# A change to a kernel

A Trainium2 kernel in raw Bass. Each change is traced through the code before it is run; then its result is given, and at the end why.

## The inputs

From the reference program:

~~~python
kernel_name = 'mk_audio_tower_d1_tok_audfeat768_r4_3a4d3a'
~~~

The reference program's inputs, by name, type and shape:

~~~text
x: float32 [8, 750, 192]
L0_tok_w_dw: float32 [192, 1, 7]
L0_tok_b_dw: float32 [192]
L0_tok_w_pw: float32 [192, 192, 1]
L0_tok_b_pw: float32 [192]
L0_tok_gamma: float32 [192]
L0_tok_beta: float32 [192]
L0_attn_w_qkv: float32 [192, 768]
L0_attn_temp: float32 [12, 1]
L0_attn_w_out: float32 [768, 192]
L0_attn_b_out: float32 [192]
L0_ffn_g1: float32 [192]
L0_ffn_b1: float32 [192]
L0_ffn_g2: float32 [192]
L0_ffn_b2: float32 [192]
L0_ffn_Wr: float32 [192]
L0_ffn_br: float32 []
L0_ffn_Wq: float32 [192, 192]
L0_ffn_bq: float32 [192]
L0_ffn_Wk: float32 [192, 192]
L0_ffn_bk: float32 [192]
L0_ffn_Wv: float32 [192, 192]
L0_ffn_bv: float32 [192]
L0_ffn_Wo: float32 [192, 192]
L0_ffn_bo: float32 [192]
L0_ffn_Wm: float32 [192, 192]
L0_ffn_bm: float32 [192]
L0_ffn_W1: float32 [192, 768]
L0_ffn_bf1: float32 [768]
L0_ffn_W2: float32 [768, 192]
L0_ffn_bf2: float32 [192]
~~~

## The kernel

This version passes the check below. Parts that the changes do not touch are left out, as marked.

~~~python
import concourse.bass as bass
from concourse import mybir
from contextlib import ExitStack
B, S, D, K = 8, 750, 192, 7
N = S // 2
P, T = 125, 3
C, CT = 96, 2
H1, IT = 12, 6
KF = N // 2 + 1
KL = D // 2 + 1
DV = D + 2
NE = N + 1
SEL = int(round(0.15 * N))
Q = 64
EPS = 1e-5
class Signal:
    def __init__(self, sem, per_batch):
        self.sem, self.per_batch = sem, per_batch
    def of(self, b, j=None):
        return self.sem, b * self.per_batch + (self.per_batch if j is None else j)
    def before(self, b, j=None):
        j = self.per_batch if j is None else j
        return self.sem, b * self.per_batch + (j - self.per_batch)
def audio_tower(nc, dram, out):
    fp32, bf16, fp32r = mybir.dt.float32, mybir.dt.bfloat16, mybir.dt.float32r
    ALU, ACT, AX = mybir.AluOpType, mybir.ActivationFunctionType, mybir.AxisListType
    with ExitStack() as ctx:
        def sb(name, shape, dt=fp32):
            return ctx.enter_context(nc.sbuf_tensor(name, shape, dt))
        def signal(name, per_batch=1):
            return Signal(ctx.enter_context(nc.semaphore(name)), per_batch)
# ... lines 32 to 43 left out
        w_out = sb("w_out_sb", [128, IT, D])
        w_k = sb("w_k_sb", [C, 2, CT, D], fp32r)
        b_k = sb("b_k_sb", [C, CT])
        w_v = sb("w_v_sb", [C + 1, 2, CT, DV], fp32r)
        w_q = sb("w_q_sb", [C + 1, CT, D])
        w_o = sb("w_o_sb", [C + 1, CT, D])
        w_m = sb("w_m_sb", [C + 1, CT, D])
        w_mp = sb("w_mp", [C + 1, 2, CT, D], fp32r)
        q_mask = sb("q_mask_sb", [C, 2])
        parity = sb("parity_sb", [C, 2])
        pair = sb("pair_sb", [128, 32])
        fold = sb("fold_sb", [128, Q])
        later = sb("later_sb", [P, P])
        slot = sb("slot_sb", [Q, 1])
        w_1 = sb("w_1_sb", [C, 2, CT, IT * 128], fp32r)
        b_1 = sb("b_1_sb", [128, IT])
        w_2 = sb("w_2_sb", [128, 2, IT, D], fp32r)
        half3 = sb("half3", [P, 2, T])
        ones = sb("ones", [P, C])
        ones_bf = sb("ones_bf", [P, Q], bf16)
        res = sb("res", [P, T, D])
        res_q = sb("res_q", [P, T, D])
        zed = sb("zed", [P, T, D])
        n2T = sb("n2T", [C, 2, CT, NE], fp32r)
        dw = sb("dw", [C + 1, CT, S])
        even = sb("even", [P, T, D])
        pooled_h = sb("pooled_h", [P, T, D])
        scratch = sb("scratch", [128, 2, CT * NE])
        fc = scratch[0:C, 0].rearrange("c (t n) -> c t n", n=NE)
        fs = scratch[0:C, 1].rearrange("c (t n) -> c t n", n=NE)
        sines = even[:, :, 0:KL]
        xh = even
        xhT = sb("xhT", [C, 2, CT, NE], fp32r)
        def norm_buffers(n):
            return (sb(f"st{n}", [P, T, 6]), sb(f"ag{n}", [P, T, 2]), sb(f"ve{n}", [P, T]), sb(f"rs{n}", [P, T]),
                    sb(f"gate{n}", [1, 1]))
# ... lines 80 to 105 left out
        pl_s = sb("pl_s", [1, 1])
        pl_r = sb("pl_r", [1, 1])
        pl_row = sb("pl_row", [1, D])
        pl = sb("pl", [C, CT])
        nsT = sb("nsT", [C + 1, CT, Q])
        msel = sb("msel", [Q, D])
        qb = sb("qb", [C, CT, 2, Q])
        nmax = sb("nmax", [128, IT])
        psum_p = sb("psum_p", [128, IT])
        rsum_p = sb("rsum_p", [128, IT])
        probs = sb("probs", [128, IT, NE])
        head_sel32 = probs[:, :, 0:128]
        w_2_32 = probs[:, :, 128:128 + D]
        w_k32 = kT[:].rearrange("c t n -> c (t n)")[:, 0:CT * D].rearrange("c (t d) -> c t d", d=D)
        w_v32 = v[0:C + 1].rearrange("c t n -> c (t n)")[:, 0:CT * (D + 1)].rearrange("c (t d) -> c t d", d=D + 1)
        probsT = sb("probsT", [P, IT, T, 128])
        spreader = sb("spreader", [128, IT, 32])
        cx0 = sb("cx0", [C, CT, Q])
        cx1 = sb("cx1", [C, CT, Q])
        cxT = sb("cxT", [C + 1, CT, Q])
        att = sb("att", [Q, D])
        w_qkv32 = probsT[0:C].rearrange("c j t q -> c (j t q)")[:, 0:CT * IT * 128].rearrange("c (t i) -> c t i", t=CT)
        n2 = sb("n2", [P, T, D])
        h2 = sb("h2", [P, T, D])
        table_hint = sb("table_hint", [1, 1])
        gelu = sb("gelu", [128, 3, NE])
        gelu_high = sb("gelu_high", [128, IT, NE], fp32r)
        gelu_low = sb("gelu_low", [128, IT, NE], fp32r)
        res_f = sb("res_f", [P, T, D])
        y_out = res_f
        xb = ctx.enter_context(nc.psum_tensor("xb", [128, 2, 512], fp32))
        yb = ctx.enter_context(nc.psum_tensor("yb", [128, 2, 512], fp32))
        zb = ctx.enter_context(nc.psum_tensor("zb", [128, 4, 512], fp32))
        taps_in = signal("taps_in", 16)
        first_in = signal("first_in", 16)
        x_ready = signal("x_ready", 16)
        dft_in = signal("dft_in", 16)
        norm_in = signal("norm_in", 16)
        qkv_in = signal("qkv_in", 16)
        head_in = signal("head_in", 16)
        rest_in = signal("rest_in", 16)
        w_1_in = signal("w_1_in", 16)
        consts = signal("consts")
# ... lines 149 to 180 left out
        q_ready, qb_done = signal("q_ready"), signal("qb_done")
        ms_ready, ms_done = signal("ms_ready"), signal("ms_done")
        ql_ready, qmax_done, prob_done = signal("ql_ready", CT), signal("qmax_done", IT), signal("prob_done", IT)
        prT_ready, prT_done = signal("prT_ready", IT), signal("prT_done", IT)
        pv_ready, rsum_done, spreader_done = signal("pv_ready"), signal("rsum_done"), signal("spreader_done")
        rsT_ready, cx0_done, cx1_done, cxT_done = signal("rsT_ready"), signal("cx0_done"), signal("cx1_done"), signal("cxT_done")
        ao_ready, att_done = signal("ao_ready"), signal("att_done")
        mix_ready, h2_done = signal("mix_ready", 2), signal("h2_done", 2)
        hz_done, h12_done = signal("hz_done"), signal("h12_done")
        bn5, ag5, ve5, rs5 = signal("bn5"), signal("ag5"), signal("ve5"), signal("rs5")
        n2t_done, n2_done = signal("n2t_done", T), signal("n2_done", T)
        n2T_ready, n2T_high, n2T_done = signal("n2T_ready"), signal("n2T_high"), signal("n2T_done")
        gelu_high_done, gelu_low_done = signal("gelu_high_done", IT), signal("gelu_low_done", IT)
        w1_ready, gelu_done = signal("w1_ready", IT), signal("gelu_done", IT)
        w2_ready, y_done, stored = signal("w2_ready", 2), signal("y_done", 2), signal("stored", 16)
        block = ctx.enter_context(nc.Block())
        def tok(t):
            return slice(P * t, P * (t + 1))
        def chan(c):
            return slice(C * c, C * (c + 1))
        def pieces(dst, name, cols=slice(None)):
            dst = dst if isinstance(dst, bass.AP) else dst[:]
            n = dst.shape[0]
            cut = n - n % 16
            src = dram[name]
            return [(dst[r0:r1, cols], src[r0:r1, cols]) for r0, r1 in ((0, cut), (cut, n)) if r1 > r0]
        firsts = pieces(w_pw, "w_pw") + pieces(dw[C:C + 1, 0, :], "ones_row")
        dfts = pieces(dft_n, "dft_n") + pieces(dft_d, "dft_d")
        norms = pieces(ident, "ident") + pieces(rows, "rows", slice(0, 2))
        qkvs = pieces(w_qkv32, "w_qkv")
        heads = (pieces(head_mask, "head_mask") + pieces(temp, "temp") + pieces(head_sel32, "head_sel") + pieces(low_rows, "low_rows")
                 + pieces(rows, "rows", slice(2, 8)))
        rests = [x for dst, name in (
            (w_out, "w_out"), (w_k32, "w_k"), (w_v32, "w_v"), (w_m, "w_m"), (w_2_32, "w_2"), (w_q, "w_q"), (w_o, "w_o"),
            (b_k, "b_k"), (q_mask, "q_mask"), (parity, "parity"), (pair, "pair"), (fold, "fold"), (later, "later"), (slot, "slot"), (b_1, "b_1"),
            (nsT[C:C + 1, 0, :], "ones_q"), (cxT[C:C + 1, 0, :], "ones_q2")) for x in pieces(dst, name)]
        MEMSETS, WEIGHTS = 5, 6
        SPLIT = MEMSETS + 2 * WEIGHTS
        FILLS, SELECTORS = 5, 6
        FIRST, DFT, NORM, QKV, HEAD, REST = (16 * len(x) for x in (firsts, dfts, norms, qkvs, heads, rests))
        def pipeline(eng, step):
            step(0, None, None, 1)
            step(1, 0, None, 2)
            step(2, 1, 0, 3)
            with eng.Fori(3, B - 1) as i:
                step(i, i - 1, i - 2, i + 1)
            step(B - 1, B - 2, B - 3, None)
            step(None, B - 1, B - 2, None)
            step(None, None, B - 1, None)
        def frames(t):
            return xb[0:P, t] if t < 2 else zb[0:P, 3]
        def score_bank(j):
            return (zb[:, 0], zb[:, 1], yb[:, 0], yb[:, 1], zb[:, 0], zb[:, 1])[j]
        def first(b):
            return isinstance(b, int) and b == 0
        @block.sync
        def _(sp):
# ... lines 238 to 245 left out
            for dst, src in qkvs:
                sp.dma_start(dst, src).then_inc(qkv_in.sem, 16)
            for dst, src in heads:
                sp.dma_start(dst, src).then_inc(head_in.sem, 16)
            def load(b):
                sp.wait_ge(*dw_done.before(b))
                sp.dma_start(x_in[:], dram["x"][b]).then_inc(x_ready.sem, 16)
            load(1)
            for dst, src in rests:
                sp.dma_start(dst, src).then_inc(rest_in.sem, 16)
            sp.wait_ge(split.sem, MEMSETS + 2)
            sp.dma_start(w_qkv32, dram["w_1"]).then_inc(w_1_in.sem, 16)
            def store(b):
                done, ring = y_done.of(b)[1], stored.before(b)[1]
                if not first(b):
                    done, ring = (v if isinstance(v, int) else sp.snap(v) for v in (done, ring))
                    sp.wait_ge(stored.sem, ring)
                sp.wait_ge(y_done.sem, done)
                sp.wait_ge(first_in.sem, FIRST)
                sp.dma_start(out[b].rearrange("(t p) d -> p t d", p=P), y_out[:]).then_inc(stored.sem, 16)
# ... lines 266 to 277 left out
        def _(dve):
            dve.memset(ones[:], 1.0).then_inc(consts.sem, 1)
            dve.memset(ones_bf[:], 1.0).then_inc(consts.sem, 1)
            dve.memset(nr[:, :, D + 1:D + 2], 1.0).then_inc(consts.sem, 1)
            dve.memset(w_s[:, :, N:NE], 1.0).then_inc(consts.sem, 1)
            dve.wait_ge(taps_in.sem, 16)
            def stats(src, buffers, bn):
                for t in range(T):
                    ins = dve.bn_stats(buffers[0][:, t, :], src[:, t, :])
                ins.then_inc(bn.sem, 1)
            def aggregate(b, buffers, bn, ag):
                dve.wait_ge(*bn.of(b))
                dve.memset(buffers[4][:], 0.0)
                for t in range(T):
                    ins = dve.bn_aggr(buffers[1][:, t, :], buffers[0][:, t, :])
                ins.then_inc(ag.sem, 1)
                dve.wait_ge(*ag.of(b))
            def plus_eps(buffers, ve):
                dve.tensor_scalar(buffers[2][:], buffers[1][:, :, 1], EPS, None, ALU.add).then_inc(ve.sem, 1)
# ... lines 297 to 329 left out
            def pool_pairs(b):
                if not first(b):
                    dve.wait_ge(*fa_ready.before(b))
                for t in range(T):
                    dve.wait_ge(*relu_done.of(b, t + 1))
                    src = frames(t)
                    dve.scalar_tensor_tensor(out=pooled_h[:, t, :], in0=src[:, D:2 * D], scalar=0.0, in1=even[:, t, :],
                                             op0=ALU.max, op1=ALU.max).then_inc(pool_done.sem, 1)
# ... lines 338 to 350 left out
            def spectrum_center(b):
                aggregate(b, ln1, bn1, ag1)
                plus_eps(ln1, ve1)
                for t in range(T):
                    dve.scalar_tensor_tensor(out=res[:, t, :], in0=res[:, t, :], scalar=ln1[1][:, t, 0:1], in1=rows[:, 0, :],
                                             op0=ALU.subtract, op1=ALU.mult).then_inc(lnt_done.sem, 1)
            def spectrum_norm(b):
                dve.wait_ge(*rs1.of(b))
                dve.wait_ge(*lnt_done.of(b))
                for t in range(T):
                    dve.scalar_tensor_tensor(out=res[:, t, :], in0=res[:, t, :], scalar=ln1[3][:, t:t + 1], in1=rows[:, 1, :],
                                             op0=ALU.mult, op1=ALU.add).then_inc(h0_done.sem, 1)
                dve.wait_ge(*h0_done.of(b))
                stats(res, ln2, bn2)
                aggregate(b, ln2, bn2, ag2)
                plus_eps(ln2, ve2)
            def second_norm(b):
                dve.wait_ge(*rs2.of(b))
                if not first(b):
                    dve.wait_ge(*xhT_ready.before(b))
                for t in range(T):
                    dve.tensor_scalar(xh[:, t, :], res[:, t, :], ln2[1][:, t, 0:1], ln2[3][:, t:t + 1],
                                      ALU.subtract, ALU.mult).then_inc(xh_done.sem, 1)
            def front_input(b):
                for c in range(CT):
                    dve.wait_ge(*xhT_high.of(b, c + 1))
                    dve.tensor_tensor(xhT[:, 1, c, 0:N], xb[0:C, c, 0:N], xhT[:, 0, c, 0:N], ALU.subtract).then_inc(xhT_done.sem, 1)
            def token_norms(b):
                if first(b):
# ... lines 380 to 388 left out
            def token_max(b):
                dve.wait_ge(*lg_ready.of(b))
                dve.tensor_reduce(lgm[:, 0:1], xb[:, 0, 0:N], AX.X, ALU.max, negate=True).then_inc(lmax_done.sem, 1)
            def token_softmax(b):
# ... lines 393 to 397 left out
                dve.wait_ge(*pi_steps.of(b, 2))
                dve.reciprocal(pi[:, N:NE], lgm[:, 3:4]).then_inc(pi_steps.sem, 1)
                dve.wait_ge(*pi_steps.of(b, 4))
                dve.tensor_copy(pi_high[:], pi[:]).then_inc(pi_steps.sem, 1)
# ... lines 402 to 404 left out
                dve.scalar_tensor_tensor(out=pi_parts[:], in0=pi_high[:], scalar=low_rows[:], in1=pi[:],
                                         op0=ALU.mult, op1=ALU.add).then_inc(pi_low_done.sem, 1)
            def token_products(b, j0, j1):
                for j in range(j0, j1):
                    dve.wait_ge(*pib_ready.of(b, j + 1))
                    dve.tensor_tensor(u[:, j, :], w_s[:, j, :], xb[:, j % 2, 0:NE], ALU.mult).then_inc(u_done.sem, 1)
                    if j > 0:
                        dots_of(b, j - 1)
                if j1 == IT:
                    dots_of(b, IT - 1)
            def dots_of(b, j):
                dve.wait_ge(*u_done.of(b, j + 1))
                dve.tensor_tensor_reduce(out=junk[:, j % 2, 0:N], in0=u[:, j, 0:N], in1=w_s[:, j, 0:N], scale=1.0, scalar=0.0,
                                         op0=ALU.mult, op1=ALU.add, accum_out=dots[:, j:j + 1]).then_inc(dots_done.sem, 1)
            def scaled_weights(b):
                if first(b):
                    dve.wait_ge(rest_in.sem, REST)
                dve.wait_ge(*dots_done.of(b))
                dve.tensor_tensor(natt[:], dots[:], u[:, :, N], ALU.mult).then_inc(att_steps.sem, 1)
# ... lines 424 to 430 left out
            def third_norm(b):
# ... lines 432 to 444 left out
                for t in range(T):
                    dve.scalar_tensor_tensor(out=nr[:, t, 0:D], in0=res[:, t, :], scalar=ln3[1][:, t, 0:1], in1=rows[:, 3, :],
                                             op0=ALU.subtract, op1=ALU.mult).then_inc(nrt_done.sem, 1)
            def third_norm_end(b):
                dve.wait_ge(*rs3.of(b))
                for t in range(T):
                    dve.wait_ge(*nrt_done.of(b, t + 1))
                    dve.scalar_tensor_tensor(out=nr[:, t, 0:D], in0=nr[:, t, 0:D], scalar=rs34[:, 1, t:t + 1], in1=rows[:, 4, :],
                                             op0=ALU.mult, op1=ALU.add).then_inc(nr_done.sem, 1)
            def block_input(b):
                if not first(b):
                    dve.wait_ge(*h2_done.before(b))
                for t in range(T):
                    dve.tensor_scalar(zed[:, t, :], res[:, t, :], ln3[1][:, t, 0:1], rs34[:, 0, t:t + 1],
                                      ALU.subtract, ALU.mult).then_inc(z_done.sem, 1)
            def pooled_row(b):
                dve.wait_ge(*pwm_high.of(b))
                dve.tensor_tensor(w_mp[C:C + 1, 1, 1, :], w_m[C:C + 1, 1, :], w_mp[C:C + 1, 0, 1, :], ALU.subtract)\
                   .then_inc(pwm_low.sem, 1)
            def routed_input(b):
                dve.wait_ge(*nT_high.of(b))
                dve.tensor_tensor(nT[0:C, 1, :, 0:N], zb[0:C, 0:2, 0:N], nT[0:C, 0, :, 0:N], ALU.subtract).then_inc(nT_done.sem, 1)
            def score_row(b):
                dve.wait_ge(*sc_row_high.of(b))
                dve.tensor_tensor(nT[C:C + 1, 1, 1, 0:N], zb[C:C + 1, 2, 0:N], nT[C:C + 1, 0, 1, 0:N], ALU.subtract)\
                   .then_inc(sc_row_done.sem, 1)
            def scores(b):
                dve.wait_ge(*sexp_done.of(b))
                dve.tensor_scalar(sexp[:], sexp[:], 1.0, None, ALU.add).then_inc(sc_steps.sem, 1)
                dve.wait_ge(*sc_steps.of(b, 1))
                dve.reciprocal(nr[:, :, D], sexp[:]).then_inc(sc_steps.sem, 1)
            def ranks(b):
# ... lines 477 to 482 left out
                for t in range(T):
# ... lines 484 to 488 left out
                    dve.scalar_tensor_tensor(out=less[:, t, tok(t)], in0=zb[0:P, 2, tok(t)], scalar=nr[:, t, D:D + 1],
                                             in1=less[:, t, tok(t)], op0=ALU.is_gt, op1=ALU.add).then_inc(less_done.sem, 1)
            def pooled_tokens(b):
                dve.wait_ge(*pl_ready.of(b))
                dve.tensor_scalar(pl_s[:], zb[0:1, 1, D + 1:D + 2], 1e-6, None, ALU.add).then_inc(pl_steps.sem, 1)
                dve.wait_ge(*pl_steps.of(b, 1))
                dve.reciprocal(pl_r[:], pl_s[:]).then_inc(pl_steps.sem, 1)
                dve.wait_ge(*pl_steps.of(b, 2))
                if not first(b):
                    dve.wait_ge(*pl_turned.before(b))
                dve.tensor_scalar(pl_row[:], zb[0:1, 1, 0:D], pl_r[:], None, ALU.mult).then_inc(pl_steps.sem, 1)
            def pooled_columns(b):
                dve.wait_ge(*pl_turned.of(b))
                if not first(b):
                    dve.wait_ge(*pwm_ready.before(b))
                dve.tensor_copy(pl[:], zb[0:C, 1, 2 * D:2 * D + CT]).then_inc(pl_done.sem, 1)
            def slots(b):
                dve.wait_ge(*rk_ready.of(b))
                if not first(b):
                    dve.wait_ge(*mix_ready.before(b))
                dve.tensor_scalar(putT[:, 0:N], zb[0:Q, 3, 0:N], slot[:], None, ALU.is_equal).then_inc(putT_done.sem, 1)
            def queries(b):
                dve.wait_ge(*q_ready.of(b))
                if not first(b):
                    dve.wait_ge(*ql_ready.before(b))
                for c in range(CT):
                    ins = dve.tensor_tensor(qb[:, c, :, :], zb[0:C, 3, Q * c:Q * c + Q].unsqueeze(1).to_broadcast([C, 2, Q]),
                                            q_mask[:].unsqueeze(2).to_broadcast([C, 2, Q]), ALU.mult)
                ins.then_inc(qb_done.sem, 1)
            def attention_max(b, j):
                dve.wait_ge(*ql_ready.of(b, 1 + j // 3))
                if j == 0 and not first(b):
                    dve.wait_ge(*prob_done.before(b))
                dve.tensor_reduce(nmax[:, j:j + 1], score_bank(j)[:, 0:N], AX.X, ALU.max, negate=True).then_inc(qmax_done.sem, 1)
            def attention_sum(b):
                dve.wait_ge(*prob_done.of(b))
                dve.reciprocal(rsum_p[:], psum_p[:]).then_inc(rsum_done.sem, 1)
                dve.wait_ge(*rsum_done.of(b))
                if not first(b):
                    dve.wait_ge(*rsT_ready.before(b))
                dve.tensor_tensor(spreader[:], rsum_p[:].unsqueeze(2).to_broadcast([128, IT, 32]),
                                  pair[:].unsqueeze(1).to_broadcast([128, IT, 32]), ALU.mult).then_inc(spreader_done.sem, 1)
# ... lines 531 to 541 left out
            def attention_out(b):
                dve.wait_ge(*ao_ready.of(b))
                dve.wait_ge(*ms_done.of(b))
                if not first(b):
                    dve.wait_ge(*mix_ready.before(b))
                dve.tensor_tensor(att[:], zb[0:Q, 1, 0:D], msel[:], ALU.subtract).then_inc(att_done.sem, 1)
            def fifth_norm(b):
                if not first(b):
# ... lines 550 to 561 left out
                for t in range(T):
                    dve.scalar_tensor_tensor(out=n2[:, t, :], in0=h2[:, t, :], scalar=ln5[1][:, t, 0:1], in1=rows[:, 5, :],
                                             op0=ALU.subtract, op1=ALU.mult).then_inc(n2t_done.sem, 1)
            def fifth_norm_end(b):
                dve.wait_ge(*rs5.of(b))
                for t in range(T):
                    dve.wait_ge(*n2t_done.of(b, t + 1))
                    dve.scalar_tensor_tensor(out=n2[:, t, :], in0=n2[:, t, :], scalar=ln5[3][:, t:t + 1], in1=rows[:, 6, :],
                                             op0=ALU.mult, op1=ALU.add).then_inc(n2_done.sem, 1)
            def forward_input(b):
                dve.wait_ge(*n2T_high.of(b))
                dve.tensor_tensor(n2T[:, 1, :, 0:N], zb[0:C, 0:2, 0:N], n2T[:, 0, :, 0:N], ALU.subtract).then_inc(n2T_done.sem, 1)
            def result(b, i):
                if i == 0:
                    dve.wait_ge(*h12_done.of(b))
                t0, t1 = ((0, 2), (2, 3))[i]
                dve.wait_ge(*w2_ready.of(b, i + 1))
                dve.tensor_tensor(y_out[:, t0:t1, :], yb[0:P, i, 0:D * (t1 - t0)].rearrange("p (t d) -> p t d", d=D),
                                  res_f[:, t0:t1, :], ALU.add).then_inc(y_done.sem, 1)
            def step(p, q, r, w):
# ... lines 582 to 618 left out
                if front:
                    token_norms(p)
                    if first(p):
                        dve.tensor_copy(head_sel[:], head_sel32).then_inc(consts.sem, 1)
                depthwise(w, *taps[4])
                if front:
# ... lines 625 to 655 left out
        def _(pool):
            pool.memset(half3[:], -0.5).then_inc(consts.sem, 1)
            pool.memset(xhT[:].bitcast(fp32), 0.0).then_inc(split.sem, 1)
            pool.memset(n2T[:].bitcast(fp32), 0.0).then_inc(split.sem, 1)
            pool.memset(nT[:].bitcast(fp32), 0.0).then_inc(split.sem, 1)
            pool.memset(w_v[:].bitcast(fp32), 0.0).then_inc(split.sem, 1)
            pool.wait_ge(split.sem, 4)
            pool.memset(nT[C:C + 1, 0, 0, :].bitcast(fp32), 1.0).then_inc(split.sem, 1)
            def split_weight(k, parts, weight):
                high, low = (parts[:, i, ..., 0:weight.shape[-1]] if len(weight.shape) == 3 else parts[:, i] for i in range(2))
                pool.tensor_copy(high, weight).then_inc(split.sem, 1)
                pool.wait_ge(split.sem, MEMSETS + 2 * k + 1)
                pool.tensor_tensor(low, weight, high, ALU.subtract).then_inc(split.sem, 1)
            def split_gelu(b, j0, j1):
                if b is None:
                    return
                for j in range(j0, j1):
                    pool.wait_ge(*gelu_high_done.of(b, j + 1))
                    pool.tensor_tensor(gelu_low[:, j, 0:N], gelu[:, j % 3, 0:N], gelu_high[:, j, 0:N], ALU.subtract)\
                        .then_inc(gelu_low_done.sem, 1)
            pool.wait_ge(consts.sem, FILLS)
            pool.wait_ge(qkv_in.sem, QKV)
            split_weight(0, w_qkv, w_qkv32)
            def power(b, out_, in_, ve, rs):
                pool.wait_ge(*ve.of(b))
                pool.tensor_tensor(out_[:], in_[:], half3[:] if len(in_.shape) == 3 else half3[:, 0, :], ALU.pow).then_inc(rs.sem, 1)
            def step(p, q, r, w):
                split_gelu(r, 0, 1)
                if p is not None:
                    power(p, ln1[3], ln1[2], ve1, rs1)
                split_gelu(r, 1, 3)
                if p is not None:
                    power(p, ln2[3], ln2[2], ve2, rs2)
                split_gelu(r, 3, IT)
                if p is not None:
                    if first(p):
                        pool.wait_ge(head_in.sem, HEAD)
                    pool.wait_ge(*xh_done.of(p))
                    pool.tensor_tensor(res[:], res[:], rows[:, 2:3, :].to_broadcast([P, T, D]), ALU.add).then_inc(hb_done.sem, 1)
                if first(p):
                    pool.wait_ge(rest_in.sem, REST)
                    pool.wait_ge(w_1_in.sem, 16)
                    split_weight(1, w_1, w_qkv32)
                    split_weight(2, w_2, w_2_32)
                    split_weight(3, w_k, w_k32)
                    split_weight(4, w_v, w_v32)
                    split_weight(5, w_mp, w_m[:])
                if q is not None:
                    power(q, ln5[3], ln5[2], ve5, rs5)
                if p is not None:
                    power(p, rs34, ve34, ve3, rs3)
                if q is not None:
                    pool.wait_ge(*h2_done.of(q))
                    pool.wait_ge(*hz_done.of(q))
                    if not first(q):
                        pool.wait_ge(*stored.before(q))
                    pool.tensor_tensor(res_f[:], res_q[:], h2[:], ALU.add).then_inc(h12_done.sem, 1)
                if p is not None:
                    pool.wait_ge(*h1_done.of(p))
                    if not first(p):
                        pool.wait_ge(*h12_done.before(p))
                    pool.tensor_tensor(res_q[:], res[:], rows[:, 7:8, :].to_broadcast([P, T, D]), ALU.add).then_inc(hz_done.sem, 1)
            pipeline(pool, step)
        @block.scalar
        def _(act):
            def relu(b):
                if not first(b):
                    act.wait_ge(*xhT_ready.before(b))
                for t in range(T):
                    act.wait_ge(*pw_ready.of(b, t + 1))
                    src = frames(t)
                    act.activation(even[:, t, :], src[:, 0:D], ACT.Relu).then_inc(relu_done.sem, 1)
            def spectrum_parts(b):
                act.wait_ge(*fa_ready.of(b))
                if not first(b):
                    act.wait_ge(*o_ready.before(b))
                act.activation(fc[:, :, 0:KF], xb[0:C, :, 0:KF], ACT.Copy)
                act.activation(fs[:, :, 0:KF], xb[0:C, :, KF:2 * KF], ACT.Copy)
                act.activation(fc[:, :, KF:N], xb[0:C, :, KF - 1:0:-1], ACT.Copy)
                act.activation(fs[:, :, KF:N], xb[0:C, :, 2 * KF - 1:KF:-1], ACT.Copy, scale=-1.0).then_inc(fcs_done.sem, 1)
            def spectrum_sines(b):
                act.wait_ge(*y_ready.of(b, 1))
                act.activation(sines, xb[0:P, 1, 0:T * KL].rearrange("p (t l) -> p t l", l=KL), ACT.Copy).then_inc(sines_done.sem, 1)
            def front_input(b):
                act.wait_ge(*xhT_ready.of(b))
                if first(b):
                    act.wait_ge(split.sem, MEMSETS)
                else:
                    act.wait_ge(*qkv_ready.before(b))
                for c in range(CT):
                    act.activation(xhT[:, 0, c, 0:N], xb[0:C, c, 0:N], ACT.Copy).then_inc(xhT_high.sem, 1)
                if first(b):
                    act.wait_ge(consts.sem, FILLS)
            def squares(b, j):
                act.wait_ge(*qkv_ready.of(b, j + 1))
                if j == 0 and not first(b):
                    act.wait_ge(*dots_done.before(b))
                    act.wait_ge(*o_ready.before(b))
                act.activation(w_s[:, j, 0:N], xb[:, j % 2, 0:N], ACT.Copy)
                act.activation(w_sq[:, j, 0:N], xb[:, j % 2, 0:N], ACT.Square, accum_out=nrm[:, j:j + 1]).then_inc(sq_done.sem, 1)
            def token_exp(b):
                act.wait_ge(*lmax_done.of(b))
                act.activation(lg[:, 0:N], xb[:, 0, 0:N], ACT.Exp, bias=lgm[:, 0:1], accum_out=lgm[:, 1:2]).then_inc(lexp_done.sem, 1)
            def scaled_weights(b):
                if first(b):
                    act.wait_ge(rest_in.sem, REST)
                act.wait_ge(*att_steps.of(b))
                for j in range(3):
                    ins = act.activation(w_oa[:, j, :], w_out[:, j, :], ACT.Copy, scale=natt[:, j:j + 1])
                ins.then_inc(woa_act_done.sem, 1)
            def routed_input(b):
                act.wait_ge(*nT_ready.of(b))
                if not first(b):
                    act.wait_ge(*mix_ready.before(b))
                else:
                    act.wait_ge(split.sem, SPLIT)
                act.activation(nT[0:C, 0, :, 0:N], zb[0:C, 0:2, 0:N], ACT.Copy).then_inc(nT_high.sem, 1)
            def keys_values(b):
                act.wait_ge(*k_ready.of(b))
# ... lines 775 to 785 left out
                for k, (t0, t1) in enumerate(((0, 2), (2, 3))):
                    src = zb[0:P, k, 0:DV * (t1 - t0)].rearrange("p (t d) -> p t d", d=DV)
                    act.activation(v[:, t0:t1, :], src[:, :, 0:D], ACT.Copy).then_inc(v_done.sem, 1)
            def score_row(b):
                act.wait_ge(*less_done.of(b))
                act.activation(nT[C:C + 1, 0, 1, 0:N], zb[C:C + 1, 2, 0:N], ACT.Copy).then_inc(sc_row_high.sem, 1)
            def pooled_row(b):
                act.wait_ge(*pwm_ready.of(b))
                if not first(b):
                    act.wait_ge(*pwm_low.before(b))
                act.activation(w_m[C:C + 1, 1, :], zb[0:1, 1, 64:64 + D], ACT.Copy).then_inc(pwm_done.sem, 1)
                act.wait_ge(*pwm_done.of(b))
                act.activation(w_mp[C:C + 1, 0, 1, :], w_m[C:C + 1, 1, :], ACT.Copy).then_inc(pwm_high.sem, 1)
            def slots(b):
                act.wait_ge(*put_ready.of(b))
                act.activation(put[:], zb[0:P, 0, 0:T * Q].rearrange("p (t q) -> p t q", q=Q), ACT.Copy).then_inc(put_done.sem, 1)
            def selected(b):
                act.wait_ge(*ns_ready.of(b))
                act.activation(nsT[0:C, 0, :], zb[0:C, 3, 0:Q], ACT.Copy)
                act.activation(nsT[:, 1, :], zb[0:C + 1, 3, Q:2 * Q], ACT.Copy).then_inc(ns_done.sem, 1)
            def selected_mix(b):
                act.wait_ge(*ms_ready.of(b))
                if not first(b):
                    act.wait_ge(*att_done.before(b))
                act.activation(msel[:], zb[0:Q, 1, 0:D], ACT.Copy).then_inc(ms_done.sem, 1)
            def exponentials(b, j):
                act.wait_ge(*qmax_done.of(b, j + 1))
                if j == 0 and first(b):
                    act.wait_ge(split.sem, SPLIT)
                elif j == 0:
                    act.wait_ge(*prT_ready.before(b))
                    act.wait_ge(*rsum_done.before(b))
                act.activation(probs[:, j, 0:N], score_bank(j)[:, 0:N], ACT.Exp, bias=nmax[:, j:j + 1],
                               accum_out=psum_p[:, j:j + 1]).then_inc(prob_done.sem, 1)
            def turned(b, j):
                act.wait_ge(*prT_ready.of(b, j + 1))
                act.activation(probsT[:, j, :, :], zb[0:P, 2 + j % 2, 0:T * 128].rearrange("p (t q) -> p t q", q=128),
                               ACT.Copy).then_inc(prT_done.sem, 1)
            def context(b):
                act.wait_ge(*pv_ready.of(b))
                if not first(b):
                    act.wait_ge(*cx1_done.before(b))
                even_rows = zb[0:C, 0, 0:4 * Q].rearrange("c (k a q) -> c k a q", k=CT, a=2)[:, :, 0, :]
                act.activation(cx0[:], even_rows, ACT.Copy, scale=parity[:, 0:1]).then_inc(cx0_done.sem, 1)
            def forward_input(b):
                act.wait_ge(*n2T_ready.of(b))
                if first(b):
                    act.wait_ge(split.sem, MEMSETS)
                else:
                    act.wait_ge(*w1_ready.before(b))
                act.activation(n2T[:, 0, :, 0:N], zb[0:C, 0:2, 0:N], ACT.Copy).then_inc(n2T_high.sem, 1)
            def gelus(b, j):
                act.wait_ge(*w1_ready.of(b, j + 1))
                if j >= 3:
                    act.wait_ge(*gelu_low_done.of(b, j - 2))
                act.activation(gelu[:, j % 3, 0:N], yb[:, j % 2, 0:N], ACT.Gelu, bias=b_1[:, j:j + 1]).then_inc(gelu_done.sem, 1)
                if j == 0 and not first(b):
                    act.wait_ge(*w2_ready.before(b))
                act.wait_ge(*gelu_done.of(b, j + 1))
                act.activation(gelu_high[:, j, 0:N], gelu[:, j % 3, 0:N], ACT.Copy).then_inc(gelu_high_done.sem, 1)
            def step(p, q, r, w):
                front, middle, last = p is not None, q is not None, r is not None
                if front:
                    relu(p)
                if middle:
                    routed_input(q)
                if front:
                    spectrum_parts(p)
                if middle:
                    keys_values(q)
                if last and middle:
                    act.activation(table_hint[:], ones[0:1, 0:1], ACT.Gelu)
                if front:
                    spectrum_sines(p)
                if middle:
                    score_row(q)
                if last:
                    gelus(r, 0)
                    gelus(r, 1)
                    gelus(r, 2)
                if middle:
                    slots(q)
                if last:
                    gelus(r, 3)
                if middle:
                    pooled_row(q)
                    selected(q)
                if last:
                    gelus(r, 4)
                    gelus(r, 5)
                if middle:
                    selected_mix(q)
                if front:
                    front_input(p)
                if last and middle:
                    act.activation(table_hint[:], ones[0:1, 0:1], ACT.Exp)
                for j in range(IT):
                    if middle:
                        exponentials(q, j)
                    if front:
                        squares(p, j)
                    if middle:
                        if j:
                            turned(q, j - 1)
                if middle:
                    turned(q, IT - 1)
                if front:
                    token_exp(p)
                if middle:
                    context(q)
                if front:
                    scaled_weights(p)
                if middle:
                    forward_input(q)
            pipeline(act, step)
        @block.tensor
        def _(pe):
            mm = pe.matmul
            def transposes(src, dst):
                for c in range(CT):
                    for t in range(T):
                        ins = pe.transpose(dst[0:C, c, tok(t)], src[:, t, chan(c)], ident[0:P, 0:P])
                return ins
            pe.wait_ge(first_in.sem, FIRST)
            def split_product(o, a, b, start, stop):
                for k, l in ((0, 0), (0, 1), (1, 0)):
                    ins = mm(o, a[:, k], b[:, l], start=start and k + l == 0, stop=stop and k == 1)
                return ins
# ... lines 914 to 932 left out
            def over_tokens(b):
                if first(b):
                    pe.wait_ge(dft_in.sem, DFT)
                pe.wait_ge(*pool_done.of(b))
                for c in range(CT):
                    for t in range(T):
                        ins = mm(xb[0:C, c, 0:2 * KF], pooled_h[:, t, chan(c)], dft_n[:, t, :], start=(t == 0), stop=(t == T - 1))
                ins.then_inc(fa_ready.sem, 1)
            def over_channels(b):
                pe.wait_ge(*fcs_done.of(b))
                for r, f in ((1, fs), (0, fc)):
                    for t in range(T):
                        for c in range(CT):
                            ins = mm(xb[0:P, r, KL * t:KL * t + KL], f[:, c, tok(t)], dft_d[:, r, c, :], start=(c == 0), stop=(c == 1))
                    ins.then_inc(y_ready.sem, 1)
            def front_input(b):
                if first(b):
                    pe.wait_ge(norm_in.sem, NORM)
                pe.wait_ge(*xh_done.of(b))
                transposes(xh, xb).then_inc(xhT_ready.sem, 1)
            def qkv(b, j):
                if j == 0:
                    if first(b):
                        pe.wait_ge(split.sem, MEMSETS + 2)
                if j >= 2:
                    pe.wait_ge(*sq_done.of(b, j - 1))
                for c in range(CT):
                    if j == 0:
                        pe.wait_ge(*xhT_done.of(b, c + 1))
                    ins = split_product(xb[:, j % 2, 0:NE], w_qkv[:, :, c, 128 * j:128 * j + 128], xhT[:, :, c, :], c == 0, c == 1)
                ins.then_inc(qkv_ready.sem, 1)
            def token_logits(b):
                pe.wait_ge(*rhead_done.of(b))
                for j in range(IT):
                    g = j % 4
                    ins = mm(xb[32 * g:32 * g + 32, 0, 0:N], rhead[:, j, :], w_sq[:, j, 0:N], start=(j < 4), stop=(j + 4 >= IT))
                ins.then_inc(lg_ready.sem, 1)
            def spread(b, j):
                if j == 0:
                    if first(b):
                        pe.wait_ge(consts.sem, SELECTORS)
                    pe.wait_ge(*pi_low_done.of(b))
                if j >= 2:
                    pe.wait_ge(*u_done.of(b, j - 1))
                mm(xb[:, j % 2, 0:NE], head_sel[:, j, :], pi_parts[:], start=True, stop=True).then_inc(pib_ready.sem, 1)
            def token_out(b):
                pe.wait_ge(*woa_done.of(b))
                pe.wait_ge(*woa_act_done.of(b))
                for t in range(T):
                    o = xb[0:P, t // 2, D * (t % 2):D * (t % 2) + D]
                    for j in range(IT):
                        ins = mm(o, u[:, j, tok(t)], w_oa[:, j, :], start=(j == 0), stop=(j == IT - 1))
                    if t:
                        ins.then_inc(o_ready.sem, 1)
            def routed_input(b):
                pe.wait_ge(*nr_done.of(b))
                if not first(b):
                    pe.wait_ge(*n2T_done.before(b))
                transposes(nr, zb).then_inc(nT_ready.sem, 1)
# ... lines 992 to 1009 left out
            def score_sums(b):
                pe.wait_ge(*kT_done.of(b))
                pe.wait_ge(*sc_steps.of(b))
                for t in range(T):
                    ins = pe.transpose(zb[0:P, 2, tok(t)], nr[:, t, D:D + 1].to_broadcast([P, P]), ident[0:P, 0:P])
                ins.then_inc(sb_ready.sem, 1)
            def pooled_sums(b):
                pe.wait_ge(*v_done.of(b))
                for t in range(T):
                    ins = mm(zb[0:1, 1, 0:D + 2], nr[:, t, D:D + 1], nr[:, t, :], start=(t == 0), stop=(t == T - 1))
                ins.then_inc(pl_ready.sem, 1)
            def pooled_columns(b):
                pe.wait_ge(*pl_steps.of(b))
                for c in range(CT):
                    ins = mm(zb[0:C, 1, 2 * D + c:2 * D + c + 1], pl_row[:, chan(c)], ones[0:1, 0:1], start=True, stop=True)
                ins.then_inc(pl_turned.sem, 1)
            def pooled_row(b):
                pe.wait_ge(*pl_done.of(b))
                for c in range(CT):
                    ins = mm(zb[0:1, 1, 64:64 + D], pl[:, c:c + 1], w_m[0:C, c, :], start=(c == 0), stop=(c == 1))
                ins.then_inc(pwm_ready.sem, 1)
            def ranks(b):
                pe.wait_ge(*less_done.of(b))
                for t in range(T):
                    ins = mm(zb[0:Q, 3, 0:N], ones_bf[:], less[:, t, 0:N], start=(t == 0), stop=(t == T - 1))
                ins.then_inc(rk_ready.sem, 1)
            def slots(b):
                pe.wait_ge(*putT_done.of(b))
                for t in range(T):
                    ins = mm(zb[0:P, 0, Q * t:Q * t + Q], putT[:, tok(t)], ident[0:Q, 0:Q], start=True, stop=True)
                ins.then_inc(put_ready.sem, 1)
            def selected(b):
                pe.wait_ge(*put_done.of(b))
                for c in range(CT):
                    cols = chan(0) if c == 0 else slice(C, D + 1)
                    for t in range(T):
                        ins = mm(zb[0:C + c, 3, Q * c:Q * c + Q], nr[:, t, cols], put[:, t, :], start=(t == 0), stop=(t == T - 1))
                ins.then_inc(ns_ready.sem, 1)
# ... lines 1048 to 1058 left out
            def logits(b, c, r):
# ... lines 1060 to 1064 left out
                if r is not None:
                    pe.wait_ge(*gelu_done.of(r, IT - 1 + c))
                for i in range(3):
                    rows32 = slice(32 * i, 32 * i + 32)
# ... lines 1069 to 1071 left out
            def turn(b, j):
                if j == 0:
                    pe.wait_ge(*sc_row_done.of(b))
                if j >= 2:
                    pe.wait_ge(*prT_done.of(b, j - 1))
                pe.wait_ge(*prob_done.of(b, j + 1))
                for t in range(T):
                    ins = pe.transpose(zb[0:P, 2 + j % 2, 128 * t:128 * t + 128], probs[:, j, tok(t)], ident[:])
                ins.then_inc(prT_ready.sem, 1)
            def values(b, c):
                pe.wait_ge(*prT_done.of(b, 3 * c + 3))
                for t in range(T):
                    for i in range(3):
                        j = 3 * c + i
                        ins = mm(zb[32 * i:32 * i + 32, 0, 128 * c:128 * c + 128], v[:, t, 32 * j:32 * j + 32], probsT[:, j, t, :],
                                 start=(t == 0), stop=(t == T - 1))
                if c == CT - 1:
                    ins.then_inc(pv_ready.sem, 1)
            def context(b):
                pe.wait_ge(*spreader_done.of(b))
                for c in range(CT):
                    ins = mm(zb[0:C, 1, 4 * Q + Q * c:5 * Q + Q * c], spreader[:, 3 * c:3 * c + 3, :].rearrange("p j d -> p (j d)"),
                             fold[:], start=True, stop=True)
                ins.then_inc(rsT_ready.sem, 1)
            def attention_out(b):
                pe.wait_ge(*cxT_done.of(b))
                mm(zb[0:Q, 1, 0:D], cxT[:, 0, :], w_o[:, 0, :], start=True, stop=False)
                mm(zb[0:Q, 1, 0:D], cxT[0:C, 1, :], w_o[0:C, 1, :], start=False, stop=True).then_inc(ao_ready.sem, 1)
            def mixed(b, t):
                if t == 0:
                    pe.wait_ge(*pwm_low.of(b))
                for c in range(CT):
                    split_product(zb[0:P, 2 + t // 2, D * (t % 2):D * (t % 2) + D], nT[:, :, c, tok(t)], w_mp[:, :, c, :], c == 0, False)
            def replaced(b, t):
                if t == 0:
                    pe.wait_ge(*att_done.of(b))
                ins = mm(zb[0:P, 2 + t // 2, D * (t % 2):D * (t % 2) + D], putT[:, tok(t)], att[:], start=False, stop=True)
                if t:
                    ins.then_inc(mix_ready.sem, 1)
            def forward_input(b):
                pe.wait_ge(*n2_done.of(b))
                transposes(n2, zb).then_inc(n2T_ready.sem, 1)
            def forward_up(b, j):
# ... lines 1115 to 1118 left out
                        pe.wait_ge(*prob_done.of(b))
                    else:
                        pe.wait_ge(*y_done.before(b))
                if j >= 2:
                    pe.wait_ge(*gelu_done.of(b, j - 1))
                for c in range(CT):
                    ins = split_product(yb[:, j % 2, 0:NE], w_1[:, :, c, 128 * j:128 * j + 128], n2T[:, :, c, :], c == 0, c == 1)
                ins.then_inc(w1_ready.sem, 1)
            def forward_down(b, t, j, q=None):
                if t + j == 0:
                    if q is not None:
                        pe.wait_ge(*prob_done.of(q))
                    pe.wait_ge(*gelu_low_done.of(b))
                    pe.wait_ge(*gelu_done.of(b))
                o = yb[0:P, t // 2, D * (t % 2):D * (t % 2) + D]
                for g, l in ((gelu_high, 0), (gelu_high, 1), (gelu_low, 0)):
                    ins = mm(o, g[:, j, tok(t)], w_2[:, l, j, :], start=(j == 0 and g is gelu_high and l == 0),
                             stop=(j == IT - 1 and g is gelu_low))
                if t and j == IT - 1:
                    ins.then_inc(w2_ready.sem, 1)
            def step(p, q, r, w):
                front, middle, last = p is not None, q is not None, r is not None
                if front:
                    pointwise(p, q)
                if last:
                    forward_up(r, 0)
                if middle:
                    routed_input(q)
                if front:
                    over_tokens(p)
# ... lines 1149 to 1228 left out
def kernel(**inputs):
# ... lines 1230 to 1234 left out
    def tiles(w, p):
        return np.ascontiguousarray(w.reshape(-1, p, w.shape[-1]).transpose(1, 0, 2))
    def with_row(w, row):
        extra = np.stack([row, np.zeros_like(row)])[None]
        return np.concatenate([tiles(w, C), extra], 0)
# ... lines 1240 to 1251 left out
    data = {
        "x": np.ascontiguousarray(x.transpose(0, 2, 1, 3)),
        "w_dw": tiles(np.concatenate([a["L0_tok_w_dw"][:, 0], a["L0_tok_b_dw"][:, None]], 1), C),
        "w_pw": with_row(a["L0_tok_w_pw"][:, :, 0].T, a["L0_tok_b_pw"]),
        "ones_row": np.ones((1, S), f),
        "dft_n": tiles(np.concatenate([np.cos(turn_n), np.sin(turn_n)], 1), P).astype(f),
# ... lines 1258 to 1266 left out
        "w_out": tiles(a["L0_attn_w_out"], 128),
        "w_k": tiles(a["L0_ffn_Wk"], C),
# ... lines 1269 to 1282 left out
        "w_2": tiles(a["L0_ffn_W2"], 128),
# ... lines 1284 to 1287 left out
    for name, value in data.items():
# ... lines 1289 to 1291 left out
        dram[name] = nc.dram_tensor(f"in_{name}", value.shape, mybir.dt.float32, kind="ExternalInput").ap()
    out = nc.dram_tensor("out_0", (B, N, D), mybir.dt.float32, kind="ExternalOutput").ap()
# ... lines 1294 to 1297 left out
~~~

## The check

Each version is built for the chip and then run in the instruction-level simulator with its race detector on. The run must end, and the outputs must be finite and agree with the reference within bounds. A version can fail by a data race, a semaphore race, a deadlock, NaN or inf, wrong values, a read of memory that it has not written, or a refusal by the build. The simulator fills memory that was never written with NaN and refuses most reads of bytes that still belong to an earlier tile.

## Change 1, to the kernel above

~~~diff
--- before.py
+++ after.py
@@ -57,7 +57,7 @@
         slot = sb("slot_sb", [Q, 1])
         w_1 = sb("w_1_sb", [C, 2, CT, IT * 128], fp32r)
         b_1 = sb("b_1_sb", [128, IT])
-        w_2 = sb("w_2_sb", [128, 2, IT, D], fp32r)
+        w_2 = sb("w_2_sb", [128, IT, D])
         half3 = sb("half3", [P, 2, T])
         ones = sb("ones", [P, C])
         ones_bf = sb("ones_bf", [P, Q], bf16)
@@ -115,7 +115,6 @@
         rsum_p = sb("rsum_p", [128, IT])
         probs = sb("probs", [128, IT, NE])
         head_sel32 = probs[:, :, 0:128]
-        w_2_32 = probs[:, :, 128:128 + D]
         w_k32 = kT[:].rearrange("c t n -> c (t n)")[:, 0:CT * D].rearrange("c (t d) -> c t d", d=D)
         w_v32 = v[0:C + 1].rearrange("c t n -> c (t n)")[:, 0:CT * (D + 1)].rearrange("c (t d) -> c t d", d=D + 1)
         probsT = sb("probsT", [P, IT, T, 128])
@@ -128,9 +127,7 @@
         n2 = sb("n2", [P, T, D])
         h2 = sb("h2", [P, T, D])
         table_hint = sb("table_hint", [1, 1])
-        gelu = sb("gelu", [128, 3, NE])
-        gelu_high = sb("gelu_high", [128, IT, NE], fp32r)
-        gelu_low = sb("gelu_low", [128, IT, NE], fp32r)
+        gelu = sb("gelu", [128, IT, NE])
         res_f = sb("res_f", [P, T, D])
         y_out = res_f
         xb = ctx.enter_context(nc.psum_tensor("xb", [128, 2, 512], fp32))
@@ -190,7 +187,6 @@
         bn5, ag5, ve5, rs5 = signal("bn5"), signal("ag5"), signal("ve5"), signal("rs5")
         n2t_done, n2_done = signal("n2t_done", T), signal("n2_done", T)
         n2T_ready, n2T_high, n2T_done = signal("n2T_ready"), signal("n2T_high"), signal("n2T_done")
-        gelu_high_done, gelu_low_done = signal("gelu_high_done", IT), signal("gelu_low_done", IT)
         w1_ready, gelu_done = signal("w1_ready", IT), signal("gelu_done", IT)
         w2_ready, y_done, stored = signal("w2_ready", 2), signal("y_done", 2), signal("stored", 16)
         block = ctx.enter_context(nc.Block())
@@ -211,10 +207,10 @@
         heads = (pieces(head_mask, "head_mask") + pieces(temp, "temp") + pieces(head_sel32, "head_sel") + pieces(low_rows, "low_rows")
                  + pieces(rows, "rows", slice(2, 8)))
         rests = [x for dst, name in (
-            (w_out, "w_out"), (w_k32, "w_k"), (w_v32, "w_v"), (w_m, "w_m"), (w_2_32, "w_2"), (w_q, "w_q"), (w_o, "w_o"),
+            (w_out, "w_out"), (w_k32, "w_k"), (w_v32, "w_v"), (w_m, "w_m"), (w_2, "w_2"), (w_q, "w_q"), (w_o, "w_o"),
             (b_k, "b_k"), (q_mask, "q_mask"), (parity, "parity"), (pair, "pair"), (fold, "fold"), (later, "later"), (slot, "slot"), (b_1, "b_1"),
             (nsT[C:C + 1, 0, :], "ones_q"), (cxT[C:C + 1, 0, :], "ones_q2")) for x in pieces(dst, name)]
-        MEMSETS, WEIGHTS = 5, 6
+        MEMSETS, WEIGHTS = 5, 5
         SPLIT = MEMSETS + 2 * WEIGHTS
         FILLS, SELECTORS = 5, 6
         FIRST, DFT, NORM, QKV, HEAD, REST = (16 * len(x) for x in (firsts, dfts, norms, qkvs, heads, rests))
@@ -666,27 +662,15 @@
                 pool.tensor_copy(high, weight).then_inc(split.sem, 1)
                 pool.wait_ge(split.sem, MEMSETS + 2 * k + 1)
                 pool.tensor_tensor(low, weight, high, ALU.subtract).then_inc(split.sem, 1)
-            def split_gelu(b, j0, j1):
-                if b is None:
-                    return
-                for j in range(j0, j1):
-                    pool.wait_ge(*gelu_high_done.of(b, j + 1))
-                    pool.tensor_tensor(gelu_low[:, j, 0:N], gelu[:, j % 3, 0:N], gelu_high[:, j, 0:N], ALU.subtract)\
-                        .then_inc(gelu_low_done.sem, 1)
-            pool.wait_ge(consts.sem, FILLS)
-            pool.wait_ge(qkv_in.sem, QKV)
             split_weight(0, w_qkv, w_qkv32)
             def power(b, out_, in_, ve, rs):
                 pool.wait_ge(*ve.of(b))
                 pool.tensor_tensor(out_[:], in_[:], half3[:] if len(in_.shape) == 3 else half3[:, 0, :], ALU.pow).then_inc(rs.sem, 1)
             def step(p, q, r, w):
-                split_gelu(r, 0, 1)
                 if p is not None:
                     power(p, ln1[3], ln1[2], ve1, rs1)
-                split_gelu(r, 1, 3)
                 if p is not None:
                     power(p, ln2[3], ln2[2], ve2, rs2)
-                split_gelu(r, 3, IT)
                 if p is not None:
                     if first(p):
                         pool.wait_ge(head_in.sem, HEAD)
@@ -696,10 +680,9 @@
                     pool.wait_ge(rest_in.sem, REST)
                     pool.wait_ge(w_1_in.sem, 16)
                     split_weight(1, w_1, w_qkv32)
-                    split_weight(2, w_2, w_2_32)
-                    split_weight(3, w_k, w_k32)
-                    split_weight(4, w_v, w_v32)
-                    split_weight(5, w_mp, w_m[:])
+                    split_weight(2, w_k, w_k32)
+                    split_weight(3, w_v, w_v32)
+                    split_weight(4, w_mp, w_m[:])
                 if q is not None:
                     power(q, ln5[3], ln5[2], ve5, rs5)
                 if p is not None:
@@ -836,13 +819,9 @@
                 act.activation(n2T[:, 0, :, 0:N], zb[0:C, 0:2, 0:N], ACT.Copy).then_inc(n2T_high.sem, 1)
             def gelus(b, j):
                 act.wait_ge(*w1_ready.of(b, j + 1))
-                if j >= 3:
-                    act.wait_ge(*gelu_low_done.of(b, j - 2))
-                act.activation(gelu[:, j % 3, 0:N], yb[:, j % 2, 0:N], ACT.Gelu, bias=b_1[:, j:j + 1]).then_inc(gelu_done.sem, 1)
                 if j == 0 and not first(b):
                     act.wait_ge(*w2_ready.before(b))
-                act.wait_ge(*gelu_done.of(b, j + 1))
-                act.activation(gelu_high[:, j, 0:N], gelu[:, j % 3, 0:N], ACT.Copy).then_inc(gelu_high_done.sem, 1)
+                act.activation(gelu[:, j, 0:N], yb[:, j % 2, 0:N], ACT.Gelu, bias=b_1[:, j:j + 1]).then_inc(gelu_done.sem, 1)
             def step(p, q, r, w):
                 front, middle, last = p is not None, q is not None, r is not None
                 if front:
@@ -1128,12 +1107,11 @@
                 if t + j == 0:
                     if q is not None:
                         pe.wait_ge(*prob_done.of(q))
-                    pe.wait_ge(*gelu_low_done.of(b))
                     pe.wait_ge(*gelu_done.of(b))
+                    if first(b):
+                        pe.wait_ge(rest_in.sem, REST)
                 o = yb[0:P, t // 2, D * (t % 2):D * (t % 2) + D]
-                for g, l in ((gelu_high, 0), (gelu_high, 1), (gelu_low, 0)):
-                    ins = mm(o, g[:, j, tok(t)], w_2[:, l, j, :], start=(j == 0 and g is gelu_high and l == 0),
-                             stop=(j == IT - 1 and g is gelu_low))
+                ins = mm(o, gelu[:, j, tok(t)], w_2[:, j, :], start=(j == 0), stop=(j == IT - 1))
                 if t and j == IT - 1:
                     ins.then_inc(w2_ready.sem, 1)
             def step(p, q, r, w):
~~~

### Trace

1. The diff, in its order.
- `w_2` becomes fp32 `[128, IT, D]`; it was an fp32r high/low pair `[128, 2, IT, D]`.
- `w_2_32`, a view of `probs[:, :, 128:128 + D]`, goes away.
- `gelu` grows from 3 slots to `IT` = 6 slots; `gelu_high` and `gelu_low` go away.
- Signals `gelu_high_done` and `gelu_low_done` go away.
- The `rests` entry for `"w_2"` now targets `w_2` itself.
- `WEIGHTS` drops from 6 to 5, so `SPLIT` drops from 17 to 15.
- On Pool: `split_gelu` and its three calls go away, and so do `pool.wait_ge(consts.sem, FILLS)` and `pool.wait_ge(qkv_in.sem, QKV)`. The weight splits are renumbered 0 to 4.
- On ScalarE: `gelus` writes `gelu[:, j, 0:N]` directly, with the `w2_ready.before(b)` wait moved ahead of it.
- On TensorE: `forward_down` issues one fp32 matmul per `(t, j)`, drops the `gelu_low_done` wait and adds a first-batch `rest_in` wait.

2. `w_2` storage. The DMA writes `w_2` under the `rest_in` semaphore. The sole printed reader is `mm(o, gelu[:, j, tok(t)], w_2[:, j, :], ...)`, with `pe.wait_ge(rest_in.sem, REST)` in front of it when `first(b)`. `pieces(w_2, "w_2")` takes `dst[:]`; 128 rows are divisible by 16, so it yields one transfer, as it did for `w_2_32`. `REST` is computed from `len(rests)` and is the full total. In the pipeline, `first(r)` holds in `step(2, 1, 0, 3)`, where `r` is the integer 0, so the wait is emitted before the first read. Later batches follow in the same queue. Closed by that wait.

3. `split` counts. Pool increments are four memsets of `xhT`, `n2T`, `nT`, `w_v`, then the row of ones in `nT`: 5 in all, which is `MEMSETS`. Each `split_weight` adds 2. For k = 0 the values reach 6 and 7, with an inner wait of 5 + 0 + 1 = 6. For k = 1 they reach 8 and 9, inner wait 8. For k = 4 they reach 14 and 15, inner wait 14. The end value 15 equals `SPLIT`, so the ScalarE waits in `routed_input` and `exponentials` can be met. Sync waits for `MEMSETS + 2` = 7, still the end of split 0. The TensorE `qkv` wait is also 7. The numbering is right.

4. `gelu` slots. Does a write of slot j for batch b meet a read from batch b−1? The reads are the TensorE matmuls of `forward_down`, and `w2_ready` (2 per batch) rises at the last matmuls for t = 1 and t = 2. TensorE matmuls complete in program order, so the full count of the previous batch covers every read. ScalarE waits `w2_ready.before(b)` at j = 0, before the first write. For b = 1 that value is 1·2 + 0 = 2, which batch 0 reaches. For j = 1 to 5 the queue follows behind. On the read side, `pe.wait_ge(*gelu_done.of(b))` is 6·(b+1), and each increment now sits on the Gelu that produces the slot. Columns read are `tok(2)` = 250..374, below N = 375, and all are written. Closed.

5. Could the moved wait deadlock? `gelus(r, 0)` needs `w1_ready` and the previous batch's down products. Those products need the previous batch's `gelu_done`, `prob_done` of a middle batch from the earlier step, and for the first batch `rest_in`. They belong to the earlier step. The forward_up wait printed for later batches, `y_done.before(b)`, itself depends on the same earlier products. No cycle shows in the printed lines; part of `forward_up` and of `step` on TensorE is left out.

6. `forward_down` operands. Both operands are fp32 in SBUF, output in `yb[0:P, t // 2, ...]` with columns at most 2·192 = 384, under 512. `start` for j = 0 and `stop` for j = 5. In bank 0, t = 0 and t = 1 occupy disjoint columns; whichever loop order the left-out lines use, the previous version also had one start per `(t)` group. The number of start flags and their places per group are unchanged. Precision becomes plain fp32, at least that of the split.

7. Removed Pool waits, first `consts`. The wait of 5 covered the VectorE fills and `half3`. Pool's only visible reader of these is `power`, using `half3`, which Pool itself wrote. Pool next meets `pool.wait_ge(split.sem, 4)`, satisfied by its own later memsets. The inner wait of split 0 also lies between. Those memsets follow the `half3` memset in Pool's queue, so the wait for their increments covers it too, whatever partitions they touch. This one is not the serious removal.

8. Removed Pool wait on `qkv_in`. Who writes `w_qkv32` before `split_weight(0, w_qkv, w_qkv32)` reads it? The view is `probsT[0:C]...`, filled by `sp.dma_start(dst, src).then_inc(qkv_in.sem, 16)` for `qkvs`. 96 rows give one piece, so `QKV` = 16. After the change the Pool stream runs: memset `half3`, four memsets, `wait_ge(split.sem, 4)`, memset of the `nT` row, then `pool.tensor_copy(high, weight)`. The `split` increments up to 4 are Pool's own; nothing from Sync enters. So is there any other edge from the `qkv_in` DMA to that copy? No Pool line between them waits on a DMA semaphore: `head_in`, `rest_in` and `w_1_in` waits come later, in `step`. A wait for `qkv_in` elsewhere, in unseen lines of another engine, could not order Pool, because Pool waits on no signal of another engine before the copy.

9. Following it: the copy reads 2·768 fp32 per partition of `probsT` while Sync's transfer into the same bytes, about 590 KB queued behind taps, `firsts`, the DFT tables and norms, is issued or still in flight. The DMA writes and the Pool reads are unordered. The following `tensor_tensor(low, weight, high, ALU.subtract)` reads the same bytes, with only the `split` wait of 6 before it. Sync later issues `w_1` into `w_qkv32` after `split` reaches 7, which no longer implies that the first DMA has landed, so two DMA writes are unordered as well. The DMA page of the Trainium skill says only the full completion count shows that data has landed.

10. Weighing. The unordered access between the `qkv_in` DMA and Pool's copy exists on every schedule and is met in the prologue, before any output. If the copy ran before any byte landed, it could instead show as unwritten memory; that depends on timing, while the missing order does not. The remaining hunks hold. The forecast is a data race on `probsT` through `w_qkv32`.

Verdict before the run: it fails with a data race (chance of passing: 3 in 100).

### Result

The version read memory that it had not written, or went out of bounds.

~~~text
RuntimeError: Attempt to read data for sbuf tensor probsT (id: 101) accessed memory that's uninitialized
~~~

## Trying a fix

Step 8 found the missing order, and step 10 named this outcome: `probsT` is read while uninitialized through its view `w_qkv32`, by Pool's split 0, after `pool.wait_ge(qkv_in.sem, QKV)` went. Restoring it before that split orders both split reads and Sync's later `w_1` overwrite.

~~~diff
--- before.py
+++ after.py
@@ -663,4 +663,5 @@
                 pool.wait_ge(split.sem, MEMSETS + 2 * k + 1)
                 pool.tensor_tensor(low, weight, high, ALU.subtract).then_inc(split.sem, 1)
+            pool.wait_ge(qkv_in.sem, QKV)
             split_weight(0, w_qkv, w_qkv32)
             def power(b, out_, in_, ve, rs):
~~~

The full count of `QKV` puts the `w_qkv` transfer before Pool's first read and, through `split` at 7, before the `w_1` transfer. Sync issues `qkvs` before any wait on `split` that is printed, so no cycle is expected. The `consts` wait stays out: `half3` precedes the memsets counted by the `split` wait of 4 in Pool's queue. The remaining risk is a left-out wait that assumes the old weight numbering, or a bound missed by the single fp32 product. Chance of passing: 86 in 100.

The patched version passed the check.

The run confirms that Pool's wait on `qkv_in` was the missing order in the simulator; the patched version was not run on a chip. The patch cures the fault and gives up only the removal of that wait. The pass also shows that the check accepts Pool without the `consts` wait. The other hunks passed together, and none was tested alone.

## Why change 1 failed

The rule that never-written memory may as a rule not be read is the checker's; the missing order follows from the code. A wait that counts only Pool's own increments cannot stand in for a DMA's completion unless something had ordered Pool after that completion before it made them. Before the change, the full `QKV` count of 16 protected the split: by the DMA page of the Trainium skill, only the full count shows that the data has landed.

On a chip (not run) nothing makes Pool wait for the load either, so the copy can take stale bytes into `w_qkv`.

The trace in hindsight. Steps 8 and 9 found the real cause. Step 10 went wrong in ranking the symptom. It wrote that unwritten memory "depends on timing, while the missing order does not", and chose the race. The code pointed to which likely comes first: ahead of the copy Pool has only memsets and its own `split` wait, while Sync puts the `qkvs` transfer behind earlier loads, as step 9 itself noted (their issuing lines are left out of the print). No printed line writes `probsT` before that transfer, so a copy that runs ahead of it meets bytes nobody wrote.

Step 9 also said that the two DMA writes, of `qkvs` and of `w_1`, are unordered; that matters only after the copy, and no run shows it. Its "about 590 KB" stands: 96 · 1536 · 4 = 589,824 bytes. Step 9's "2·768 fp32 per partition" is right as well.

Step 7 was right that the `consts` removal was not the serious one: the patched version passed without that wait.

To carry over. When a wait on a load's semaphore is deleted along with a removed block, check whether any later instruction in that queue, or one ordered only through its signals, relied on it for the loaded bytes, and whether another wait still gives that order. If none does, nothing wrote the bytes earlier and the load is queued late, an uninitialized read is likely to be reported before a race.
